# A change to a kernel

A Trainium2 kernel in raw Bass. Each change is traced through the code before it is run; then its result is given, and at the end why.

## The inputs

From the reference program:

~~~python
kernel_name = 'mk_conv_seq_d4_conv_nchw128_r2_268997'
~~~

The reference program's inputs, by name, type and shape:

~~~text
x: float32 [8, 64, 32, 32]
L0_conv_qkv_w: float32 [192, 64]
L0_conv_proj_w: float32 [64, 64]
L0_conv_attn_gn_g: float32 [64]
L0_conv_attn_gn_b: float32 [64]
L0_conv_he_dw_w: float32 [192, 1, 3, 3]
L0_conv_he_gn1_g: float32 [192]
L0_conv_he_gn1_b: float32 [192]
L0_conv_he_pw_w: float32 [192, 192]
L0_conv_he_gn2_g: float32 [192]
L0_conv_he_gn2_b: float32 [192]
L0_conv_alpha: float32 [1]
L0_conv_ffn_w1: float32 [128, 64]
L0_conv_ffn_gn1_g: float32 [128]
L0_conv_ffn_gn1_b: float32 [128]
L0_conv_ffn_w2: float32 [64, 128]
L0_conv_ffn_gn2_g: float32 [64]
L0_conv_ffn_gn2_b: float32 [64]
L1_conv_conv1_w: float32 [64, 64, 3, 3]
L1_conv_add1_w: float32 [64, 64, 3, 3]
L1_conv_bn1_g: float32 [64]
L1_conv_bn1_b: float32 [64]
L1_conv_conv2_w: float32 [64, 64, 3, 3]
L1_conv_add2_w: float32 [64, 64, 3, 3]
L1_conv_bn2_g: float32 [64]
L1_conv_bn2_b: float32 [64]
L2_conv_w1: float32 [64, 64, 3, 3]
L2_conv_w2: float32 [64, 64, 3, 3]
L2_conv_gamma1: float32 [64]
L2_conv_beta1: float32 [64]
L2_conv_mean1: float32 [64]
L2_conv_var1: float32 [64]
L2_conv_gamma2: float32 [64]
L2_conv_beta2: float32 [64]
L2_conv_mean2: float32 [64]
L2_conv_var2: float32 [64]
L3_conv_rb_w1: float32 [64, 64, 3, 3]
L3_conv_rb_b1: float32 [64]
L3_conv_rb_bn1: float32 [4, 64]
L3_conv_rb_w2: float32 [64, 64, 3, 3]
L3_conv_rb_b2: float32 [64]
L3_conv_rb_bn2: float32 [4, 64]
L3_conv_off_w: float32 [54, 64, 3, 3]
L3_conv_off_b: float32 [54]
L3_conv_dc_w: float32 [64, 64, 3, 3]
L3_conv_dc_b: float32 [64]
L3_conv_bn1: float32 [4, 64]
L3_conv_cv2_w: float32 [64, 64, 1, 1]
L3_conv_bn2: float32 [4, 64]
~~~

## The kernel

This version passes the check below. Parts that the changes do not touch are left out, as marked.

~~~python
from contextlib import ExitStack
import numpy as np
import concourse.bass as bass
from concourse import mybir
F32 = mybir.dt.float32
BF16 = mybir.dt.bfloat16
I32 = mybir.dt.int32
ALU = mybir.AluOpType
ACT = mybir.ActivationFunctionType
AX = mybir.AxisListType
ds = bass.ds
B, CH, H, W = 8, 64, 32, 32
HALVES = 2
NB = B // HALVES
PX = H * W
HP, WP = H + 2, W + 2
TAPS = 9
BANK = 512
NBANK = NB * PX // BANK
HW2 = H // 2
NTOK = HW2 * HW2
HEADS, HD = 8, 8
# ... lines 23 to 29 left out
DG = 2
CG = CH // DG
TP = H + 2
NENT = TP * TP
TILES = PX // 128
STEPS = TILES * HALVES
GK = DG * TAPS
# ... lines 37 to 105 left out
SMALL = ["ident", "mean8", "mean4", "sum8", "mean_pair", "half_nat", "half_perm", "head", "sub", "slots", "adder_out",
# ... lines 107 to 110 left out
class Stats:
# ... lines 112 to 117 left out
        self.scale, self.bias = sb(name + "_scale", [128, m]), sb(name + "_bias", [128, m])
        self.eps = None
    def dve(self, v, m, gamma, beta, eps, n=0):
        mean, dev, var, scale, bias = (t[:, 0:m] for t in (self.mean, self.dev, self.var, self.scale, self.bias))
# ... lines 122 to 151 left out
def program(nc, A, C, out):
    tables = [nc.dram_tensor(f"neighbours{b}", [HALVES * DG * NENT, 4 * CG], F32).ap() for b in range(NB)]
    outer = ExitStack()
    with outer:
        def osb(n, s, d=F32):
            return outer.enter_context(nc.sbuf_tensor(n, s, d))
        K = {n: osb("c_" + n, [128, C[n].shape[1]]) for n in SMALL}
        X = osb("X", [128, NB * PX])
        XP = osb("XP", [128, NB, HP, WP])
        PS = outer.enter_context(nc.psum_tensor("PS", [128, NBANK, BANK], F32))
# ... lines 162 to 178 left out
        def bank(k):
            return PS[:, k, :]
# ... lines 181 to 186 left out
                def sem(n):
                    if recycle:
                        recycled.append(nc.alloc_semaphore(name=f"{fn.__name__}_{n}"))
                        return recycled[-1]
                    return st.enter_context(nc.semaphore(f"{fn.__name__}_{n}"))
# ... lines 192 to 230 left out
        def attention(st, sb, sem):
            loads, vecs, ll_done, w_ps, w_sb = (sem(n) for n in ("loads", "vecs", "ll_done", "w_ps", "w_sb"))
# ... lines 233 to 255 left out
            with nc.Block() as blk:
                @blk.sync
                def _(sp):
                    def load(dst, src, done=loads):
                        sp.dma_start(dst, src).then_inc(done, 16)
# ... lines 261 to 280 left out
                    sp.wait_ge(loads, nload[0])
                @blk.scalar
                def _(a):
                    def load(dst, src):
                        a.dma_start(dst, src).then_inc(raws, 16)
# ... lines 286 to 298 left out
                    a.activation(KT[:, :, :, :].rearrange("p b t c -> p (b t c)"),
                                 PS[:, 6:8, :].rearrange("p a f -> p (a f)"), ACT.Copy).then_inc(kt_sb, 1)
                    a.wait_ge(dev_in, 1)
                    a.activation(SLOPE[:, :], row_sq[:, :], ACT.Sqrt, scale=STEP ** 2).then_inc(dev_done, 1)
# ... lines 303 to 309 left out
                def _(t):
                    t.wait_ge(loads, nload[0])
                    t.wait_ge(raws, nraw[0])
                    t.wait_ge(w_sb, 1)
# ... lines 314 to 316 left out
                    mm.then_inc(w_ps, 1)
                    t.wait_ge(w_sb, 2)
# ... lines 319 to 339 left out
                    t.wait_ge(w_sb, 2)
# ... lines 341 to 366 left out
                def _(v):
# ... lines 368 to 375 left out
                    v.drain().then_inc(w_sb, 1)
                    v.wait_ge(loads, nload[0])
# ... lines 378 to 394 left out
                    v.wait_ge(w_ps, 1)
# ... lines 396 to 401 left out
                    v.drain().then_inc(w_sb, 1)
# ... lines 403 to 467 left out
        def top_k(st, sb, sem):
            queried, s_ps, counted, aimed, signed, e_sb, cut, chosen, turned, pt_sb, o_ps, o_sb = (
                sem(n) for n in ("queried", "s_ps", "counted", "aimed", "signed", "e_sb", "cut", "chosen", "turned",
                                 "pt_sb", "o_ps", "o_sb"))
            ranked, checked, redo_in, redo_ps, ahead, zeroed, cleared, diag, dw_ps, dw_sb = (
                sem(n) for n in ("ranked", "checked", "redo_in", "redo_ps", "ahead", "zeroed", "cleared", "diag",
# ... lines 474 to 489 left out
            after = sb("after", [128, GROUPS, 4, CAND])
# ... lines 491 to 515 left out
            with nc.Block() as blk:
# ... lines 517 to 520 left out
                            g.tensor_scalar(DIAG[:, s, tap, :], K["ident"][:, :], HE[:, s, tap:tap + 1], None, ALU.mult)
# ... lines 522 to 529 left out
                def _(sp):
                    n = [0]
                    def load(dst, src):
                        sp.dma_start(dst, src).then_inc(ahead, 16)
# ... lines 534 to 561 left out
                    for table in tables:
                        for part in table.rearrange("r f -> (r f)").rearrange("(n p f) -> n p f", n=4, p=128):
                            sp.dma_start(part, zero[:, :]).then_inc(cleared, 16)
                    sp.wait_ge(ahead, n[0])
                    sp.wait_ge(cleared, 16 * 4 * NB)
# ... lines 567 to 630 left out
                def _(a):
# ... lines 632 to 639 left out
                    def count_aim(g):
# ... lines 641 to 643 left out
                        for u in range(4):
                            a.activation(sign[:, g % 2, u, :], scored(g)[:, u, :], ACT.Sign,
                                         bias=nthr[:, g % 2, u:u + 1], accum_out=over[:, g % 2, u:u + 1])
                        a.drain().then_inc(signed, 1)
                    def exponentials(g):
                        if g >= 2:
                            a.wait_ge(chosen, g - 1)
                        a.activation(flat(E[:, g % 2]), PS[:, 2 * (g % 2):2 * (g % 2) + 2, :]
                                     .rearrange("p a f -> p (a f)"), ACT.Exp, scale=float(HD) ** -0.5).then_inc(e_sb, 1)
                    def weights(g):
                        a.wait_ge(turned, g + 1)
                        if g:
                            a.wait_ge(o_ps, g)
                        a.activation(flat(PT[:, :, :]), PS[:, 4:6, :].rearrange("p a f -> p (a f)"),
                                     ACT.Copy).then_inc(pt_sb, 1)
                    def sums(g):
                        b, hh = g // 8, g % 8
                        a.wait_ge(o_ps, g + 1)
                        a.activation(SUMSj[:, b, :, hh, :], PS[:, 6, 0:4 * D1].rearrange("p (a m) -> p a m", a=2),
                                     ACT.Copy).then_inc(o_sb, 1)
                    def take_depthwise(g):
                        for s, k, tap in piece_of(g):
                            if tap == TAPS - 1:
                                a.wait_ge(dw_ps, 2 * s + k + 1)
                                a.activation(DWf[:, s, BANK * k:BANK * k + BANK], PS[:, 7, :],
                                             ACT.Copy).then_inc(dw_sb, 1)
# ... lines 670 to 687 left out
                def _(v):
# ... lines 689 to 702 left out
                    def select(g):
                        v.wait_ge(signed, g + 1)
                        v.wait_ge(e_sb, g + 1)
# ... lines 706 to 754 left out
        def top_k_exact(st, sb, sem):
# ... lines 756 to 758 left out
            stage = sb("stage", [128, 2, 2, 128])
            S = sb("S", [128, 4, NTOK])
# ... lines 761 to 770 left out
            with nc.Block() as blk:
# ... lines 772 to 778 left out
                def _(a):
                    def queries(g):
                        for par in range(2):
                            b, hh = (g >> 3), (g & 7)
                            a.activation(stage[:, par, :, :], qk_all[:, 0, ds(b * NTOK, NTOK)]
                                         .rearrange("p (t n) -> p t n", t=2), ACT.Copy,
                                         scale=K["head"][:, ds(hh * 2 + par, 1)])
                        a.drain().then_inc(staged, 1)
                    def take_scores(g):
                        a.wait_ge(s_ps, g + 1)
                        a.activation(flat(S), PS[:, 0:2, :].rearrange("p a f -> p (a f)"), ACT.Copy,
                                     scale=float(HD) ** -0.5)
# ... lines 791 to 794 left out
                    def finish(g, left):
                        a.wait_ge(p_done, g + 1)
                        a.activation(flat(EW), flat(WK), ACT.Exp)
                        a.drain().then_inc(e_done, 1)
                        a.wait_ge(pt_ps, g + 1)
                        a.activation(flat(PT), PS[:, 2:4, :].rearrange("p a f -> p (a f)"), ACT.Copy).then_inc(pt_sb, 1)
                        if left >= 1:
                            exponentials(g + 1)
                        if left >= 2:
                            a.wait_ge(s_used, g + 2)
                            take_scores(g + 2)
                        if left >= 3:
                            queries(g + 3)
                        a.wait_ge(o_ps, g + 1)
                        a.activation(SUMSf[:, ds(g * 4 * D1, 4 * D1)], PS[:, 4, 0:4 * D1], ACT.Copy)
                        a.drain()
# ... lines 811 to 888 left out
                    v.tensor_scalar(minus[:, :], K["ident"][:, :], -1.0, None, ALU.mult)
# ... lines 890 to 897 left out
        def high_bands(st, sb, sem):
            at_ps, at_sb, pr_ps, o_done = (sem(n) for n in ("at_ps", "at_sb", "pr_ps", "o_done"))
            AO = sb("AO", [128, NB * NTOK])
            Y = sb("Y", [128, NB, NTOK])
# ... lines 902 to 918 left out
            with nc.Block() as blk:
# ... lines 920 to 985 left out
                def _(a):
                    a.wait_ge(at_ps, 1)
                    a.activation(AO[:, :], PS[:, 0:2, :].rearrange("p a f -> p (a f)"), ACT.Copy).then_inc(at_sb, 1)
                    gn.act(a, 12)
                    a.wait_ge(silu_in, 1)
                    for m in range(12):
                        a.activation(act[:, m // NB, m % NB, :], dwf[:, m // NB, m % NB, :], ACT.Silu,
                                     scale=gn.scale[:, m:m + 1], bias=gn.bias[:, m:m + 1])
# ... lines 994 to 1024 left out
        def feed_forward(st, sb, sem):
# ... lines 1026 to 1031 left out
            with nc.Block() as blk:
# ... lines 1033 to 1055 left out
                def _(a):
                    for u in range(16):
                        a.wait_ge(f_ps, u + 1)
                        a.activation(f1[:, u // 8, BANK * (u % 8):BANK * (u % 8) + BANK], PS[:, u % 7, :],
                                     ACT.Copy).then_inc(f_sb, 1)
# ... lines 1061 to 1068 left out
                    for k in range(NBANK):
                        a.wait_ge(r_ps, k + 1)
                        a.activation(f2[:, BANK * k:BANK * k + BANK], PS[:, k % 7, :], ACT.Copy).then_inc(r_sb, 1)
# ... lines 1072 to 1109 left out
        def block_weights(v, dst, ps9, masks, cols=CH):
            for h in range(HALVES):
                v.tensor_scalar(dst[:, :, 64 * h:64 * h + cols], ps9, K[masks][:, h:h + 1], None, ALU.mult)
        def adder_weights(st, sb, sem):
            loads, w_ps = sem("loads"), sem("w_ps")
            total = sb("total", [128, CH])
            sign, signed = sb("sign", [128, TAPS * CH]), sb("signed", [128, TAPS, CH])
            with nc.Block() as blk:
                @blk.sync
                def _(sp):
                    sp.dma_start(sign[:, :], C["adder_sign"]).then_inc(loads, 16)
                    sp.wait_ge(loads, 16)
                @blk.gpsimd
                def _(g):
                    g.wait_ge(w_ps, 4)
# ... lines 1125 to 1127 left out
                def _(t):
                    for q in range(4):
# ... lines 1130 to 1132 left out
                        mm.then_inc(w_ps, 1)
                @blk.vector
                def _(v):
                    for q in range(4):
                        ps9 = PS[:, 2 * q:2 * q + 2, :].rearrange("p a (t o) -> p (a t) o", o=CH)[:, 0:TAPS, :]
                        v.wait_ge(w_ps, q + 1)
                        i = q // 2
                        if q % 2 == 0:
                            block_weights(v, WC[i], ps9, "half_perm" if q else "half_nat")
                            continue
                        v.tensor_copy(AW[i][:, :, :], ps9)
                        v.tensor_scalar(AN[i][:, :, :], ps9, -1.0, None, ALU.mult)
                        v.drain()
                        v.wait_ge(loads, 16)
# ... lines 1147 to 1149 left out
                        v.tensor_reduce(total[:, :], signed[:, :, :].rearrange("p t o -> p o t"), AX.X, ALU.add)
                        v.drain()
                        for h in range(HALVES):
                            v.tensor_scalar(WSUM[i][:, :].rearrange("p (j h i) -> p j h i", j=NJ, h=2)[:, :, h],
                                            total[:, :].rearrange("p (j i) -> p j i", i=NI),
                                            K["half_nat"][:, h:h + 1], None, ALU.mult)
                    v.drain()
        phase(adder_weights)
        class Quantiser:
            def __init__(self, sem, spare):
# ... lines 1160 to 1162 left out
                self.tanh, self.one_set, self.m_sb, self.m_ps, self.q_sb, self.w_ps = (
                    sem("q_" + n) for n in ("tanh", "one_set", "m_sb", "m_ps", "q_sb", "w_ps"))
# ... lines 1165 to 1171 left out
            def dve(self, v):
# ... lines 1173 to 1180 left out
                v.tensor_reduce(self.top, self.row, AX.X, ALU.max)
# ... lines 1182 to 1198 left out
            def pe_before(self, t, k):
                if k == 2:
                    t.wait_ge(self.m_sb, 1)
                    for i in range(2):
                        mm = t.matmul(PS[0:1, NBANK - 1, 64 * i:64 * i + 64], self.big[:, i:i + 1],
                                      K["ident"][0:64, 0:64], start=True, stop=True)
# ... lines 1205 to 1212 left out
            def pe_turn(self, t):
                for i in range(2):
                    for tap in range(TAPS):
                        mm = t.matmul(PS[:, 4 + 2 * i + tap // 8, 64 * (tap % 8):64 * (tap % 8) + 64],
                                      RAW2[:, i, :, tap], K["ident"][0:64, 0:64], start=True, stop=True)
                mm.then_inc(self.w_ps, 1)
            def dve_weights(self, v):
                v.wait_ge(self.w_ps, 1)
                for i, w in enumerate((W1, W2)):
                    block_weights(v, w, PS[:, 4 + 2 * i:6 + 2 * i, :].rearrange("p a (t o) -> p (a t) o", o=CH)
                                  [:, 0:TAPS, :], "half_nat")
                v.drain()
        def adder_layer(layer, src):
            def run(st, sb, sem):
                CP = sb("CP", [128, NB, HP, WP])
# ... lines 1228 to 1240 left out
                CBANK = CHUNK * PX // BANK
# ... lines 1242 to 1246 left out
                def made(ch, ty, r, engine):
                    return ty * mine[engine][-1] + (ch * 3 * mine[engine][-1] + mine[engine][r])
# ... lines 1249 to 1255 left out
                def weight(ty, tx, j, i):
                    return ds(ty * 3 * CH + (tx * CH + NI * j + i), 1)
                with nc.Block() as blk:
# ... lines 1259 to 1280 left out
                    def _(t):
                        for slot in range(SLOTS):
                            t.sem_inc(z_free[slot], 1)
                        for k in range(NBANK):
                            if quantiser:
                                quantiser.pe_before(t, k)
                            for tap in range(TAPS):
                                mm = t.matmul(bank(k), WC[layer][:, tap, :], patch(src, k, tap), start=(tap == 0),
                                              stop=(tap == TAPS - 1))
# ... lines 1290 to 1294 left out
                        for ch in range(NB // CHUNK):
                            banks = range(CBANK * ch, CBANK * ch + CBANK)
                            t.wait_ge(c_sb, CBANK * ch + CBANK)
                            for k in banks:
                                t.matmul(bank(k), WSUM[layer][:, :], ones[:, :].broadcast_to([128, BANK]),
                                         start=True, stop=False, skip_group_check=True)
                            with t.Fori(0, 3, 1) as ty:
                                for r, row in enumerate(rows):
                                    t.wait_ge(z_dve, made(ch, ty, r, "dve"))
                                    t.wait_ge(z_act, made(ch, ty, r, "act"))
                                    for k in banks:
                                        for j, (i, _, _) in enumerate(row):
                                            c = BANK * (k % CBANK)
                                            mm = t.matmul(PS[32 * j:32 * j + 32, k, :],
                                                          K["adder_out"][:, 32 * i:32 * i + 32],
                                                          Z[:, r % SLOTS, j, c:c + BANK], start=False, stop=False,
# ... lines 1311 to 1313 left out
                            for k in banks:
                                mm = t.matmul(bank(k), K["adder_x"][:, :], px_bank(BOX, k), start=False, stop=True,
                                              skip_group_check=True)
                            mm.then_inc(s_ps, 1)
                        gn.pe(t, 1, K["mean_pair"][:, :])
                        if layer:
                            t.wait_ge(normed, 1)
                            for k in range(NBANK):
                                t.matmul(bank(k), K["to_nat"][:, :], SO[:, BANK * k:BANK * k + BANK],
                                         start=True, stop=True).then_inc(nat_ps, 1)
                    @blk.scalar
                    def _(a):
# ... lines 1326 to 1328 left out
                        for k in range(NBANK):
                            a.wait_ge(c_ps, k + 1)
                            a.activation(px_bank(CP[:, :, 1:H + 1, 1:W + 1], k), bank2(k), ACT.Copy)\
                             .then_inc(c_sb, 1)
                        a.wait_ge(c_sb, NBANK)
                        for ch in range(NB // CHUNK):
                            with a.Fori(0, 3, 1) as ty:
                                for r, row in enumerate(rows):
# ... lines 1337 to 1340 left out
                                    for j, i, tx in maps:
                                        op = a.activation(z(r, j), seen(ch, ty, tx), ACT.Relu,
                                                          bias=ANf[:, weight(ty, tx, j, i)])
                                    op.then_inc(z_act, 1)
                            a.wait_ge(s_ps, ch + 1)
                            for k in range(CBANK * ch, CBANK * ch + CBANK):
                                a.activation(SO[:, BANK * k:BANK * k + BANK], bank(k), ACT.Copy).then_inc(s_sb, 1)
                        gn.act(a, 1)
                        if not layer:
                            a.wait_ge(normed, 1)
                            for b in range(NB):
                                a.activation(P2[:, b, 1:H + 1, 1:W + 1],
                                             SO[:, PX * b:PX * b + PX].rearrange("p (y x) -> p y x", y=H), ACT.Relu,
                                             scale=gn.scale[:, 0:1], bias=gn.bias[:, 0:1])
                            a.drain()
                    @blk.vector
                    def _(v):
# ... lines 1358 to 1382 left out
                        for k in range(NBANK):
                            v.wait_ge(s_sb, k + 1)
                            v.bn_stats(st6[:, k, :], SO[:, BANK * k:BANK * k + BANK])
# ... lines 1386 to 1391 left out
                        v.tensor_scalar(SO, SO, gn.scale[:, 0:1], gn.bias[:, 0:1], ALU.mult, ALU.add)
                        v.drain().then_inc(normed, 1)
                        for k in range(NBANK):
                            v.wait_ge(nat_ps, k + 1)
                            v.tensor_tensor(X[:, BANK * k:BANK * k + BANK], bank(k), X[:, BANK * k:BANK * k + BANK],
                                            ALU.add)
                        v.drain()
                        v.tensor_scalar(X[:, :], X[:, :], 0.0, None, ALU.max)
# ... lines 1400 to 1413 left out
        WB = [l3(f"WB{i}", [128, TAPS, 128]) for i in range(3)]
        INV, SHIFT = l3("INV", [128, 4]), l3("SHIFT", [128, 4])
        DC = l3("DC", [128, 5, CH])
        CV2 = l3("CV2", [128, 1, 128])
        AP = l3("AP", [128, NB, HP, WP], BF16)
        T1 = P2
        NG = STEPS * GK
# ... lines 1421 to 1427 stand in the diff
            VAL = sb("VAL", [128, 2, GK, CG])
            VT = sb("VT", [128, 2, 5, 128])
            Y = sb("Y", [128, 2, BANK])
            U = sb("U", [128, 2, BANK])
            T = sb("T", [128, PX])
            H2, OFF = sb("H2", [128, PX]), sb("OFF", [128, PX])
            HT, OT = sb("HT", [128, TILES, 128]), sb("OT", [128, TILES, 128])
            pos, low, above = sb("pos", [128, 2, NG]), sb("low", [128, 2, NG]), sb("above", [128, 2, NG])
            whole = sb("whole", [128, 2, NG], I32)
            mask = sb("mask", [128, STEPS, GK])
            IDX = sb("IDX", [128, 2, STEPS, GK], I32)
            W4 = sb("W4", [128, 2, STEPS, GK, 4])
            raw = [G[i][0:64, :, :].rearrange("p k f -> p (k f)")[:, 0:128 * TAPS].rearrange("p (c t) -> p c t", t=TAPS)
                   for i in range(3)]
            rest = G[3][0:64, :, :].rearrange("p k f -> p (k f)")
            rawdc = rest[:, 0:CH * TAPS].rearrange("p (c t) -> p c t", t=TAPS)
            dcs = rest[:, CH * TAPS:2 * CH * TAPS].rearrange("p (k c) -> p k c", c=CG)
            rawcv = rest[:, 2 * CH * TAPS:2 * CH * TAPS + 128]
            root2, root3 = sb("root2", [128, 2]), sb("root3", [128, 4])
            loads, gridded, cleared, root, rooted, split, w_ps, w_sb, scaled = (
                sem(n) for n in ("loads", "gridded", "cleared", "root", "rooted", "split", "w_ps", "w_sb", "scaled"))
            NLOAD = 16 * (1 + HALVES * (len(ws) + 1))
            quant_ps, quant_sb, acts, layer2_ps, layer2 = (
                sem(n) for n in ("quant_ps", "quant_sb", "acts", "layer2_ps", "layer2"))
            block1_ps, block1, block2_ps, block2 = (sem(n) for n in ("block1_ps", "block1", "block2_ps", "block2"))
            off_ps, off_sb, off_t_ps, off_t, h_t_ps, h_t, masked, indexed = (
                sem(n) for n in ("off_ps", "off_sb", "off_t_ps", "off_t", "h_t_ps", "h_t", "masked", "indexed"))
            stored = [sem(f"stored{b}") for b in range(NB)]
            arrived = [sem(f"arrived{i}") for i in range(RING)]
# ... lines 1457 to 1462 stand in the diff
            PREimg = PRE.rearrange("p k (y x) -> p (k y) x", x=W)
            NSTORE = 4 * 4 * HALVES * DG
            per_bank = 4 * HALVES
            def image(b):
                return slice(PX * b, PX * b + PX)
            def inner(t, b):
# ... lines 1469 to 1471 left out
            def convolve(t, w, src, b):
                for k in range(2):
                    for tap in range(TAPS):
                        mm = t.matmul(PS[:, 6 + k, :], w[:, tap, :], patch(src, 2 * b + k, tap), start=(tap == 0),
                                      stop=(tap == TAPS - 1))
                return mm
            def turn(t, src):
                for tl in range(TILES):
                    mm = t.transpose(PS[:, 6 + tl // 4, 128 * (tl % 4):128 * (tl % 4) + 128],
                                     src[:, 128 * tl:128 * tl + 128], K["ident"][:, :])
                return mm
            def stage_pe(t, b, s):
# ... lines 1484 to 1490 left out
                elif s == 2:
                    if b == 0:
                        t.wait_ge(w_sb, 1)
                    t.wait_ge(layer2, b + 1)
                    convolve(t, WB[0], XP, b).then_inc(block1_ps, 1)
                elif s == 3:
                    t.wait_ge(block1, b + 1)
                    convolve(t, WB[1], T1, b).then_inc(block2_ps, 1)
                elif s == 4:
# ... lines 1500 to 1505 stand in the diff
                    t.wait_ge(off_sb, b + 1)
                    turn(t, OFF).then_inc(off_t_ps, 1)
            def stage_act(a, b, s):
                if s == 0:
                    a.wait_ge(quant_ps, b + 1)
                    a.activation(T[:, :], PREf, ACT.Identity, scale=INV2[:, 0:1], bias=SHIFT2[:, 0:1])\
                     .then_inc(quant_sb, 1)
                elif s == 2:
                    a.wait_ge(block1_ps, b + 1)
                    a.activation(inner(T1, b), PREimg, ACT.Relu, scale=INV[:, 0:1], bias=SHIFT[:, 0:1])\
                     .then_inc(block1, 1)
                elif s == 4:
# ... lines 1518 to 1520 left out
                    a.activation(HT[:, :, :].rearrange("p t c -> p (t c)"), PREf, ACT.Copy).then_inc(h_t, 1)
                elif s == 5:
                    a.wait_ge(off_ps, b + 1)
                    a.activation(OFF[:, :], PREf, ACT.Identity, bias=BIAS3[:, 4:5]).then_inc(off_sb, 1)
                elif s == 6:
                    a.wait_ge(off_t_ps, b + 1)
                    a.activation(OT[:, :, :].rearrange("p t c -> p (t c)"), PREf, ACT.Copy)
                    a.drain().then_inc(off_t, 1)
                    a.activation(mask[:, :, :], off3[:, :, 2 * GK:3 * GK], ACT.Sigmoid).then_inc(masked, 1)
            def stage_dve(v, b, s):
# ... lines 1531 to 1538 left out
                elif s == 1:
                    v.wait_ge(layer2_ps, b + 1)
                    v.scalar_tensor_tensor(out=T[:, :], in0=PREf, scalar=INV2[:, 1:2], in1=X[:, image(b)],
# ... lines 1542 to 1549 left out
                    v.tensor_scalar(X[:, image(b)], T[:, :], 1.0 / LEVELS, None, ALU.mult)
                    v.tensor_scalar(inner(XP, b), square(T[:, :]), 1.0 / LEVELS, None, ALU.mult)
                    v.drain().then_inc(layer2, 1)
                elif s == 3:
                    v.wait_ge(block2_ps, b + 1)
                    v.scalar_tensor_tensor(out=H2[:, :], in0=PREf, scalar=INV[:, 1:2], in1=X[:, image(b)],
                                           op0=ALU.mult, op1=ALU.add)
                    v.drain()
                    v.tensor_scalar(H2[:, :], H2[:, :], SHIFT[:, 1:2], 0.0, ALU.add, ALU.max)
# ... lines 1559 to 1561 left out
                elif s == 6:
                    v.wait_ge(off_t, b + 1)
                    v.wait_ge(gridded, 48)
                    p3 = pos[:, :, :].rearrange("p a (t k) -> p a t k", k=GK)
                    for axis in range(2):
                        v.tensor_tensor(p3[:, axis], off3[:, :, axis:2 * GK:2],
                                        GR[:, axis, :].rearrange("p (t k) -> p t k", k=GK), ALU.add)
# ... lines 1569 to 1587 left out
                    v.tensor_copy(IDX[:, b % 2].rearrange("p t k -> p (t k)"), low[:, 0, :])
                    v.drain().then_inc(indexed, 1)
                    v.wait_ge(masked, b + 1)
                    mk = mask[:, :, :].rearrange("p t k -> p (t k)")
                    w4 = W4[:, b % 2].rearrange("p t k c -> p (t k) c")
                    v.tensor_tensor(above[:, 0, :], above[:, 0, :], mk, ALU.mult)
                    v.tensor_tensor(pos[:, 0, :], pos[:, 0, :], mk, ALU.mult)
# ... lines 1595 to 1637 stand in the diff
                    g.memset(AP[:, :, :, :], 0.0)
                    g.memset(WB[2][:, :, :], 0.0)
                    g.drain().then_inc(cleared, 1)
                    for th in range(NB * STEPS):
                        b, step = th // STEPS, th % STEPS
                        if step == 0:
                            g.wait_ge(indexed, b + 1)
                            g.wait_ge(stored[b], 16 * NSTORE)
                        if th >= RING:
                            g.wait_ge(used, th - RING + 1)
                        for k in range(GK):
                            g.indirect_dma_start(G[th % RING][:, k, :], None, tables[b],
                                                 bass.IndirectOffsetOnAxis(ap=IDX[:, b % 2, step, k:k + 1], axis=0))\
                             .then_inc(arrived[th % RING], 16)
                @blk.sync
                def _(sp):
                    def load(dst, src):
                        sp.dma_start(dst, src).then_inc(loads, 16)
                    load(rawdc, A["L3_conv_dc_w"].rearrange("o c ky kx -> o c (ky kx)"))
                    for h in range(HALVES):
                        for i, n in enumerate(ws):
                            load(raw[i][0:A["L3_conv_" + n].shape[0], 64 * h:64 * h + 64, :],
                                 A["L3_conv_" + n].rearrange("o c ky kx -> o c (ky kx)"))
                        load(rawcv[:, 64 * h:64 * h + 64], A["L3_conv_cv2_w"].rearrange("o c ky kx -> o (c ky kx)"))
                    for i, g in enumerate(GRIDS):
                        sp.dma_start(GR[:, i, :], C[g]).then_inc(gridded, 16)
                    sp.wait_ge(loads, NLOAD)
                    def write(b):
                        for h in range(HALVES):
                            sp.dma_start(out[NB * h + b].rearrange("c y x -> c (y x)"),
                                         X[64 * h:64 * h + 64, image(b)]).then_inc(written, 16)
                    for b in range(NB):
                        table = tables[b].rearrange("(q ey ex) (k c) -> q ey ex k c", q=HALVES * DG, ey=TP, k=4)
                        sp.wait_ge(h_t, b + 1)
                        for yr in range(4):
                            for dy in range(2):
                                for dx in range(2):
                                    first = yr - dy + 1
                                    for q in range(HALVES * DG):
                                        sp.dma_start(
                                            table[q, first:first + 29:4, 1 - dx:1 - dx + W, 2 * dy + dx, :]
                                            .rearrange("e x c -> x e c"),
                                            HT[32 * yr:32 * yr + 32, :, CG * q:CG * q + CG])\
                                          .then_inc(stored[b], 16)
                        if b:
                            sp.wait_ge(final, 2 * b)
                            write(b - 1)
                    sp.wait_ge(final, 2 * NB)
                    write(NB - 1)
                    sp.wait_ge(written, 16 * HALVES * NB)
                    for b in range(NB):
                        sp.wait_ge(stored[b], 16 * NSTORE)
# ... lines 1690 to 1700 stand in the diff
                        v.tensor_reduce(VAL[:, th % 2, :, :], gt[:, :, :].rearrange("p k (q c) -> p k c q", q=4),
# ... lines 1702 to 1718 stand in the diff
                    v.wait_ge(rooted, 1)
                    v.reciprocal(INV2[:, :], root2[:, :])
                    v.reciprocal(INV[:, :], root3[:, :])
                    v.tensor_tensor(SHIFT[:, :], BIAS3[:, 0:4], BV3[:, 2, :], ALU.subtract)
                    v.drain()
                    v.tensor_tensor(INV2[:, :], INV2[:, :], BV2[:, 0, :], ALU.mult)
                    v.tensor_tensor(INV[:, :], INV[:, :], BV3[:, 0, :], ALU.mult)
                    v.drain()
                    v.tensor_tensor(SHIFT2[:, :], INV2[:, :], BV2[:, 2, :], ALU.mult)
                    v.tensor_tensor(SHIFT[:, :], SHIFT[:, :], INV[:, :], ALU.mult)
                    v.drain()
                    v.tensor_tensor(SHIFT2[:, :], BV2[:, 1, :], SHIFT2[:, :], ALU.subtract)
                    v.tensor_tensor(SHIFT[:, :], SHIFT[:, :], BV3[:, 1, :], ALU.add)
                    v.tensor_scalar(INV2[:, 0:1], INV2[:, 0:1], 1.0 / LEVELS, None, ALU.mult)
                    v.tensor_scalar(INV2[:, 1:2], INV2[:, 1:2], 1.0 / LEVELS ** 2, None, ALU.mult)
                    v.drain().then_inc(scaled, 1)
                    v.wait_ge(loads, NLOAD)
                    for d in range(DG):
                        v.tensor_copy(dcs[:, TAPS * d:TAPS * d + TAPS, :],
# ... lines 1738 to 1744 stand in the diff
                        tl, h, k = th // 2, th % 2, th // per_bank
                        t.wait_ge(val, th + 1)
                        if th >= 2:
                            t.wait_ge(t_sb, th - 1)
                        flat = VAL[:, th % 2, :, :].rearrange("p k c -> p (k c)")
                        for c in range(5):
                            n = min(128, GK * CG - 128 * c)
                            o = 128 * c if c < 4 else 128 * (th % 2)
                            mm = t.transpose(PS[0:n, th % 2 if c < 4 else 2, o:o + 128],
                                             flat[:, 128 * c:128 * c + n], K["ident"][:, :])
# ... lines 1755 to 1792 stand in the diff
    import numpy as _np
    import concourse.bacc as _bacc
    from concourse import mybir as _mybir
    from concourse.bass_utils import run_bass_kernel_spmd as _run
    nc = _bacc.Bacc("TRN2", target_bir_lowering=False, num_devices=1)
    arrays, args, consts = {}, {}, {}
    for name, value in inputs.items():
# ... lines 1800 to 1805 left out
    out = nc.dram_tensor("out", (B, CH, H, W), F32, kind="ExternalOutput").ap()
# ... lines 1807 to 1809 left out
~~~

## The check

Each version is built for the chip and then run in the instruction-level simulator with its race detector on. The run must end, and the outputs must be finite and agree with the reference within bounds. A version can fail by a data race, a semaphore race, a deadlock, NaN or inf, wrong values, a read of memory that it has not written, or a refusal by the build. The simulator fills memory that was never written with NaN and refuses most reads of bytes that still belong to an earlier tile.

## Change 1, to the kernel above

~~~diff
--- before.py
+++ after.py
@@ -1421,7 +1421,6 @@
         GR = l3("GR", [128, 3, NG])
         def sampler(st, sb, sem):
             STAGES = 7
-            AT_STEP = {0: 0, 1: 1, 3: 2, 4: 3, 6: 4, 7: 5, 8: 6}
             RING = 4
             ws = ("rb_w1", "rb_w2", "off_w")
             G = [sb(f"G{i}", [128, GK, 4 * CG]) for i in range(RING)]
@@ -1457,6 +1456,8 @@
             used, val, t_ps, t_sb, d_ps, d_sb, leaky, e_ps, e_sb, final, written = (
                 sem(n) for n in ("used", "val", "t_ps", "t_sb", "d_ps", "d_sb", "leaky", "e_ps", "e_sb", "final",
                                  "written"))
+            valued, weighed = (sem(n) for n in ("valued", "weighed"))
+            WP = PS[:, 5, 0:GK * 4]
             off3 = OT[:, :, :].rearrange("p t (h c) -> p (t h) c", h=HALVES)
             PRE = PS[:, 6:8, :]
             PREf = PRE.rearrange("p k f -> p (k f)")
@@ -1500,6 +1501,8 @@
                     t.wait_ge(block2, b + 1)
                     turn(t, H2).then_inc(h_t_ps, 1)
                 elif s == 5:
+                    if b == 0:
+                        t.wait_ge(w_sb, 2)
                     t.wait_ge(h_t, b + 1)
                     convolve(t, WB[2], XP, b).then_inc(off_ps, 1)
                 else:
@@ -1595,43 +1598,53 @@
                     v.drain()
                     for c, (wy, wx) in enumerate(((above, above), (above, pos), (pos, above), (pos, pos))):
                         v.tensor_tensor(w4[:, :, c], wy[:, 0, :], wx[:, 1, :], ALU.mult)
-                    v.drain()
-            def weights_pe(t):
-                t.wait_ge(loads, NLOAD)
-                t.wait_ge(split, 1)
-                for i in range(3):
+                    v.drain().then_inc(valued, 1)
+            def weights_pe(t, part):
+                if part == 0:
+                    t.wait_ge(loads, NLOAD)
+                for i in ((0, 1), (2,))[part]:
                     m = A["L3_conv_" + ws[i]].shape[0]
                     for tap in range(TAPS):
-                        t.matmul(PS[:, 2 * i + tap // 8, 64 * (tap % 8):64 * (tap % 8) + m],
-                                 raw[i][0:m, :, tap], K["ident"][0:m, 0:m], start=True, stop=True)
-                t.matmul(PS[:, 1, 64:128], rawcv, K["ident"][0:64, 0:64], start=True, stop=True)
-                for c in range(5):
-                    n = min(4, GK - 4 * c) * CG
-                    mm = t.matmul(PS[0:n, 1, 128 + 64 * c:192 + 64 * c],
-                                  dcs.rearrange("o g c -> o (g c)")[:, 128 * c:128 * c + n],
-                                  K["ident"][0:64, 0:64], start=True, stop=True)
+                        mm = t.transpose(PS[:, 2 * i + tap // 8, 64 * (tap % 8):64 * (tap % 8) + m],
+                                         raw[i][0:m, :, tap], K["ident"][0:m, 0:m])
+                if part == 1:
+                    t.wait_ge(split, 1)
+                    t.transpose(PS[:, 5, 64:128], rawcv, K["ident"][0:64, 0:64])
+                    for c in range(5):
+                        n = min(4, GK - 4 * c) * CG
+                        mm = t.transpose(PS[0:n, 5, 128 + 64 * c:192 + 64 * c],
+                                         dcs.rearrange("o g c -> o (g c)")[:, 128 * c:128 * c + n],
+                                         K["ident"][0:64, 0:64])
                 mm.then_inc(w_ps, 1)
-            def weights_dve(v):
-                v.wait_ge(w_ps, 1)
-                v.wait_ge(cleared, 1)
-                for i in range(3):
+            def halved(a, dst, ps9, cols):
+                for h in range(HALVES):
+                    a.activation(dst[:, :, 64 * h:64 * h + cols], ps9, ACT.Copy, scale=K["half_nat"][:, h:h + 1])
+            def weights_act(a, part):
+                a.wait_ge(w_ps, part + 1)
+                if part:
+                    a.wait_ge(cleared, 1)
+                for i in ((0, 1), (2,))[part]:
                     m = A["L3_conv_" + ws[i]].shape[0]
-                    block_weights(v, WB[i], PS[:, 2 * i:2 * i + 2, :].rearrange("p a (t o) -> p (a t) o", o=CH)
-                                  [:, 0:TAPS, 0:m], "half_nat", m)
-                block_weights(v, CV2, PS[:, 1:2, 64:128], "half_nat")
-                v.tensor_copy(DC[:, 0:4, :], PS[:, 1, 128:384].rearrange("p (a o) -> p a o", o=CH))
-                v.tensor_copy(DC[0:64, 4, :], PS[0:64, 1, 384:448])
-                v.drain().then_inc(w_sb, 1)
-            def steps(engine, stage, weights, sample):
+                    halved(a, WB[i], PS[:, 2 * i:2 * i + 2, :].rearrange("p a (t o) -> p (a t) o", o=CH)
+                           [:, 0:TAPS, 0:m], m)
+                if part:
+                    halved(a, CV2, PS[:, 5:6, 64:128], 64)
+                    a.activation(DC[:, 0:4, :], PS[:, 5, 128:384].rearrange("p (a o) -> p a o", o=CH), ACT.Copy)
+                    a.activation(DC[0:64, 4, :], PS[0:64, 5, 384:448], ACT.Copy)
+                a.drain().then_inc(w_sb, 1)
+            def steps(engine, stage, weights, sample, finish, lag):
                 for s in range(STAGES):
                     stage(engine, 0, s)
-                    if s == 0 and weights:
-                        weights(engine)
+                    if s < 2 and weights:
+                        weights(engine, s)
                 for th in range(NB * STEPS):
                     sample(th)
-                    b, step = th // STEPS, th % STEPS
-                    if b + 1 < NB and step in AT_STEP:
-                        stage(engine, b + 1, AT_STEP[step])
+                    if th % per_bank == 0 and th:
+                        finish(th // per_bank - 1)
+                    b, s = th // STEPS, th % STEPS - lag
+                    if b + 1 < NB and s in range(STAGES):
+                        stage(engine, b + 1, s)
+                finish(NB * STEPS // per_bank - 1)
             with nc.Block() as blk:
                 @blk.gpsimd
                 def _(g):
@@ -1690,11 +1703,11 @@
                 @blk.vector
                 def _(v):
                     def sample(th):
-                        gt, w4 = G[th % RING], W4[:, (th // STEPS) % 2, th % STEPS]
+                        gt = G[th % RING]
                         v.wait_ge(arrived[th % RING], 16 * GK * (th // RING + 1))
+                        v.wait_ge(weighed, th + 1)
                         g3 = gt[:, :, :].rearrange("p k (q c) -> p (k q) c", q=4)
-                        v.tensor_tensor(g3, g3, w4.rearrange("p k q -> p (k q)").unsqueeze(2)
-                                        .broadcast_to([128, GK * 4, CG]), ALU.mult)
+                        v.tensor_tensor(g3, g3, WP.unsqueeze(2).broadcast_to([128, GK * 4, CG]), ALU.mult)
                         v.drain()
                         if th >= 2:
                             v.wait_ge(t_ps, th - 1)
@@ -1702,17 +1715,16 @@
                                         AX.X, ALU.add)
                         v.drain().then_inc(val, 1)
                         v.sem_inc(used, 1)
-                        if th % per_bank == per_bank - 1:
-                            k = th // per_bank
-                            y, u, x = Y[:, k % 2, :], U[:, k % 2, :], X[:, BANK * k:BANK * k + BANK]
-                            v.wait_ge(d_sb, k + 1)
-                            v.scalar_tensor_tensor(out=y, in0=y, scalar=0.1, in1=y, op0=ALU.mult, op1=ALU.max)
-                            v.drain().then_inc(leaky, 1)
-                            v.wait_ge(e_sb, k + 1)
-                            v.scalar_tensor_tensor(out=u, in0=u, scalar=0.1, in1=u, op0=ALU.mult, op1=ALU.max)
-                            v.drain()
-                            v.tensor_tensor(x, x, u, ALU.add)
-                            v.drain().then_inc(final, 1)
+                    def finish(k):
+                        y, u, x = Y[:, k % 2, :], U[:, k % 2, :], X[:, BANK * k:BANK * k + BANK]
+                        v.wait_ge(d_sb, k + 1)
+                        v.scalar_tensor_tensor(out=y, in0=y, scalar=0.1, in1=y, op0=ALU.mult, op1=ALU.max)
+                        v.drain().then_inc(leaky, 1)
+                        v.wait_ge(e_sb, k + 1)
+                        v.scalar_tensor_tensor(out=u, in0=u, scalar=0.1, in1=u, op0=ALU.mult, op1=ALU.max)
+                        v.drain()
+                        v.tensor_tensor(x, x, u, ALU.add)
+                        v.drain().then_inc(final, 1)
                     v.tensor_scalar(INV2[:, :], BV2[:, 3, :], 1e-5, None, ALU.add)
                     v.tensor_scalar(INV[:, :], BV3[:, 3, :], 1e-5, None, ALU.add)
                     v.drain().then_inc(root, 1)
@@ -1738,7 +1750,7 @@
                                       rawdc[:, CG * d:CG * d + CG, :].rearrange("o c k -> o k c"))
                     v.drain().then_inc(split, 1)
                     v.wait_ge(cleared, 1)
-                    steps(v, stage_dve, weights_dve, sample)
+                    steps(v, stage_dve, None, sample, finish, 1)
                 @blk.tensor
                 def _(t):
                     def sample(th):
@@ -1755,38 +1767,50 @@
                         mm.then_inc(t_ps, 1)
                         t.wait_ge(t_sb, th + 1)
                         if th % per_bank == 0 and k >= 2:
-                            t.wait_ge(d_sb, k - 1)
+                            t.wait_ge(e_sb, k - 1)
                         for c in range(5):
                             n = min(128, GK * CG - 128 * c)
                             mm = t.matmul(PS[64 * h:64 * h + 64, 3 + k % 2, 128 * (tl % 4):128 * (tl % 4) + 128],
                                           DC[0:n, c, :], VT[0:n, th % 2, c, :], start=(c == 0), stop=(c == 4))
                         if th % per_bank == per_bank - 1:
                             mm.then_inc(d_ps, 1)
-                            t.wait_ge(leaky, k + 1)
-                            t.matmul(bank(5), CV2[:, 0, :], Y[:, k % 2, :], start=True, stop=True).then_inc(e_ps, 1)
-                    steps(t, stage_pe, weights_pe, sample)
+                    def finish(k):
+                        t.wait_ge(leaky, k + 1)
+                        t.matmul(bank(3 + k % 2), CV2[:, 0, :], Y[:, k % 2, :], start=True, stop=True)\
+                            .then_inc(e_ps, 1)
+                    steps(t, stage_pe, weights_pe, sample, finish, 0)
                 @blk.scalar
                 def _(a):
                     def sample(th):
                         k = th // per_bank
+                        if th == 0:
+                            weigh(0)
                         a.wait_ge(t_ps, th + 1)
                         a.activation(VT[:, th % 2, 0:4, :], PS[:, th % 2, :].rearrange("p (a c) -> p a c", c=128),
                                      ACT.Copy)
                         a.activation(VT[0:64, th % 2, 4, :], PS[0:64, 2, 128 * (th % 2):128 * (th % 2) + 128], ACT.Copy)
                         a.drain().then_inc(t_sb, 1)
+                        if th + 1 < NB * STEPS:
+                            weigh(th + 1)
                         if th % per_bank == per_bank - 1:
                             a.wait_ge(d_ps, k + 1)
                             a.activation(Y[:, k % 2, :], bank(3 + k % 2), ACT.Identity, scale=INV[:, 2:3],
                                          bias=SHIFT[:, 2:3]).then_inc(d_sb, 1)
-                            a.wait_ge(e_ps, k + 1)
-                            a.activation(U[:, k % 2, :], bank(5), ACT.Identity, scale=INV[:, 3:4],
-                                         bias=SHIFT[:, 3:4]).then_inc(e_sb, 1)
+                    def weigh(th):
+                        b, step = th // STEPS, th % STEPS
+                        if step == 0:
+                            a.wait_ge(valued, b + 1)
+                        a.activation(WP, W4[:, b % 2, step].rearrange("p k q -> p (k q)"), ACT.Copy).then_inc(weighed, 1)
+                    def finish(k):
+                        a.wait_ge(e_ps, k + 1)
+                        a.activation(U[:, k % 2, :], bank(3 + k % 2), ACT.Identity, scale=INV[:, 3:4],
+                                     bias=SHIFT[:, 3:4]).then_inc(e_sb, 1)
                     a.wait_ge(root, 1)
                     a.activation(root2[:, :], INV2[:, :], ACT.Sqrt)
                     a.activation(root3[:, :], INV[:, :], ACT.Sqrt)
                     a.drain().then_inc(rooted, 1)
                     a.wait_ge(scaled, 1)
-                    steps(a, stage_act, None, sample)
+                    steps(a, stage_act, weights_act, sample, finish, 1)
         phase(sampler)
         lay3.close()
 def kernel(**inputs):
~~~

### Trace

1. Hunks in order.
 - AT_STEP is removed.
 - Semaphores `valued` and `weighed` are added, with `WP = PS[:, 5, 0:GK * 4]`, which is 72 fp32 of bank 5.
 - PE stage 5 waits `w_sb` 2 at b == 0.
 - DVE stage 6 ends with an increment of `valued`.
 - The weight setup is split in two parts. PE uses transposes, and evacuation moves from DVE to ACT. CV2 and DC scratch moves from bank 1 to bank 5.
 - `steps` gains `finish` and `lag`.
 - The DVE sample multiplies by WP instead of W4.
 - The bank tail becomes `finish(k)`, run one sample late. The second matmul goes to `bank(3 + k % 2)` instead of bank 5.
 - The PE bank reuse wait becomes `e_sb`.
 - ACT gains `weigh`.

 Constants: TILES = 8, STEPS = 16, GK = 18, NB = 4, per_bank = 8, 64 samples and 8 banks.

2. Weight layout.
 - Part 0 covers i = 0, 1. Taps 0–7 go to banks 0 and 2, and tap 8 goes to banks 1 and 3.
 - Part 1 has taps 0–7 of i = 2 in bank 4 and tap 8 in bank 5, columns 0 to m.
 - rawcv takes bank 5 columns 64:128. The five DC pieces take 128:448, the last with n = min(4, 18-16)*32 = 64 partitions.
 - Nothing overlaps if m ≤ 64, and 64-column tap slots already require that.
 - ACT reads only `0:m`, 64:128, 128:384 and `PS[0:64, 5, 384:448]`, all of which were written. DC rows 64–127 of piece 4 stay unwritten, and the sample reads `DC[0:n, c, :]` with n = 64. That closes it.

3. Are the transposes legal? `raw[i][0:m, :, tap]` is [m,128] and the identity is [m,m], so the output is [128,m], fp32 to fp32. The Trainium skill's PSUM page says a transpose writes the input dtype uncast, and its warning about paired slots concerns 1- and 2-byte elements only. No accumulation group shares these banks at that time. The value equals the old product with the identity.

4. Order of the weights.
 - PE part 0 waits `loads`. Part 1 also waits `split`, which DVE raises before its `steps`, so it cannot depend on the weights.
 - ACT waits `w_ps` 1, then 2. Part 1 also waits `cleared`, which follows the gpsimd memset of WB[2]. WB[0] and WB[1] are written full width (two times 64 columns), so they need no memset.
 - PE stage 2 waits `w_sb` 1 (WB[0], WB[1]), and stage 5 waits `w_sb` 2 (WB[2], CV2, DC).
 - Could ACT part 0, reading banks 0–3, collide with PE? Meanwhile PE is in stage 1 (banks 6, 7) or part 1 (banks 4, 5), then stage 2 (banks 6, 7). Sample 0 writes bank 0 only after `val`, which follows `weighed`, which follows both ACT parts. No collision.
 - `raw` aliases G. The first gather waits `indexed` 1, which follows DVE stage 6, `off_t`, and ACT after part 1. Closed.

5. The operands of `halved`: an ACT Copy with a [128,1] fp32 scale, the same form that `queries` uses with `K["head"]`, here from PSUM to SBUF. Shapes are [128,9,m] to [128,9,m], and [128,1,64] for CV2. ACT may read PSUM.

6. WP is single-buffered. Can `weigh(th+1)` overwrite it under the DVE read of sample th?
 - ACT runs `weigh(th + 1)` after `a.wait_ge(t_ps, th + 1)`.
 - That needs PE past `t.wait_ge(val, th + 1)`, and DVE increments `val` after the multiply, a drain and the reduce.
 - So at th = 0, WP(1) is written only after DVE finished with WP(0). For th = 62 the last weigh is 63, and th = 63 is stopped by the `th + 1 < NB * STEPS` test.
 - DVE waits `weighed` th+1: weigh(0) gives 1, and weigh(63) gives 64. The counts agree.

7. Who else touches bank 5? After part 1, PE writes banks 0, 1, 2 (transposes), 3/4 (DC and CV2) and 6/7 (stages). The old `bank(5)` matmul is gone. ACT's own earlier bank 5 reads are followed by `a.drain()`. DVE and ACT alternate by semaphore, so the same-bank collision that the skill's PSUM page warns of cannot arise.

8. The multiply has one PSUM input and one SBUF input, writing SBUF. The page allows at most one PSUM tensor input for VectorE, and there is one. The broadcast is [128,72,32], matching g3.

9. W4 lifetime.
 - Batch b is read by `weigh` of th = 16b to 16b+15.
 - `valued` b+1 is awaited at step 0. For batch 1, weigh(16) is in ACT sample 15, and DVE did stage 6 of b = 1 at th = 7 (lag 1).
 - DVE overwrites the same half for b = 2 at th = 23, having waited `weighed` 24, so weighs 0–15 are complete. Closed.

10. Stage progress in a middle trip, batch 0 preparing b = 1, with PE at lag 0 and ACT and DVE at lag 1.
 - th = 0: PE stage 0.
 - th = 1: ACT stage 0 needs only that, and DVE stage 0 can follow.
 - th = 2: PE stage 2 waits `layer2`, which DVE gives after its own sample 2. That sample needs weighed 3 from ACT sample 2-1.
 - th = 3: PE stage 3 waits ACT stage 2. ACT reaches it after t_ps 4, already issued by PE sample 3.
 - th = 4, 5, 6: the same pattern with DVE stage 3, ACT stage 4, ACT stage 5.
 - th = 7: ACT does VT, weigh(8) and Y, then stage 6; DVE sample 7 is done, and DVE stage 6 waits `off_t` and `masked`.

 Could weigh be stuck behind a stage? In the printed lines each ACT stage waits on a PE stage issued at the previous th. No cycle is found. The waits in stage 0 and stage 1 are partly left out, but they are unchanged.

11. `finish` by hand.
 - th = 8: all engines do sample 8 first. DVE finish(0) waits d_sb 1 (ACT sample 7) and gives leaky 1. PE finish(0) writes bank 3 and gives e_ps 1. ACT finish(0) writes U and gives e_sb 1. DVE then gives final 1.
 - th = 16: PE sample 16 waits e_sb 1, already given, before writing bank 3. Then finish(1) uses bank 4.
 - th = 56: k = 7 waits e_sb 6, from finish(5) at th = 48.
 - After th = 63, finish(7) runs on each engine, so final reaches 8.

12. Bank 3/4 hazards. PE finish(k) overwrites bank 3 + k % 2 only after leaky k+1, which follows d_sb k+1, ACT's completed read. Sample 8(k+1) writes the other bank. The bank is next used by k+2, which waits `e_sb` ≥ k+1, the completed ACT read in finish(k). The changed wait matches the changed bank.

13. Y and U. ACT writes Y[k%2] at sample 8k+7, after its own finish(k-2) waited e_ps, so PE has read the old Y and DVE finished it before leaky. U[k%2] is rewritten after e_ps k+1, which descends from leaky k+1, after DVE's drain of finish(k-2). Both are ordered.

14. Output. SP waits `final` 2b, which now arrives at th = 16b. For b = 1 it writes image 0 and then needs h_t 3, made at th = 21. This later final does not delay any needed table store into a cycle, since finish(1) at th = 16 depends on no store for batch 2. X banks 2b and 2b+1 are not touched by preparation of b+1.

15. Weighing. No fault was found. The riskiest new access is the single-buffered WP write by ACT while DVE reads, closed by `a.wait_ge(t_ps, th + 1)` ahead of `weigh(th + 1)`. The next is the reuse of banks 3/4, closed by `t.wait_ge(e_sb, k - 1)`. The forecast is a pass, with a residue for left-out stage lines.

Verdict before the run: it passes the check (chance of passing: 88 in 100).

### Result

The version passed the check. It also gave the right result on a Trainium2 chip.

## Why change 1 passed

A near version failed with a data race:

~~~text
PsumBankConflict: PSUM bank conflict (core 0): PE WRITE(PS) and the earlier Activation READ(PS) both use PSUM bank 1, partitions 0-31, and nothing orders them: the earlier instruction is Activation instruction #1454 and engine PE is only synchronized with Activation instructions through #1452.
Prior Instruction I-21724 : ACT Activation out=[dt.float32@WB0_set+64:[[1152, 128], [128, 9], [1, 64]]] in=[dt.float32@PS_set:[[4096, 128], [1, 576]], 0, dt.float32@c_half_nat_set+1:[[2, 128], [1, 1]], 0] func=ActivationFunctionType.Copy 
[cut]
~~~

From that version to this one:

~~~diff
--- before.py
+++ after.py
@@ -1610,8 +1610,8 @@
                 if part == 1:
                     t.wait_ge(split, 1)
-                    t.transpose(PS[:, 1, 64:128], rawcv, K["ident"][0:64, 0:64])
+                    t.transpose(PS[:, 5, 64:128], rawcv, K["ident"][0:64, 0:64])
                     for c in range(5):
                         n = min(4, GK - 4 * c) * CG
-                        mm = t.transpose(PS[0:n, 1, 128 + 64 * c:192 + 64 * c],
+                        mm = t.transpose(PS[0:n, 5, 128 + 64 * c:192 + 64 * c],
                                          dcs.rearrange("o g c -> o (g c)")[:, 128 * c:128 * c + n],
                                          K["ident"][0:64, 0:64])
@@ -1629,7 +1629,7 @@
                            [:, 0:TAPS, 0:m], m)
                 if part:
-                    halved(a, CV2, PS[:, 1:2, 64:128], 64)
-                    a.activation(DC[:, 0:4, :], PS[:, 1, 128:384].rearrange("p (a o) -> p a o", o=CH), ACT.Copy)
-                    a.activation(DC[0:64, 4, :], PS[0:64, 1, 384:448], ACT.Copy)
+                    halved(a, CV2, PS[:, 5:6, 64:128], 64)
+                    a.activation(DC[:, 0:4, :], PS[:, 5, 128:384].rearrange("p (a o) -> p a o", o=CH), ACT.Copy)
+                    a.activation(DC[0:64, 4, :], PS[0:64, 5, 384:448], ACT.Copy)
                 a.drain().then_inc(w_sb, 1)
             def steps(engine, stage, weights, sample, finish, lag):
~~~

The easiest place to break was the two-part weight setup. PE part 1 waits only for `split`, and part 0's `loads` wait comes earlier. Neither orders it behind ACT part 0, which may still be reading.

ACT part 0 reads `PS[:, 2 * i:2 * i + 2, :]` for i = 0 and 1. Its 9 × 64 = 576 columns per matrix run 64 columns into banks 1 and 3. Part 1 must therefore avoid banks 0 to 3. It does: `off_w` fills bank 4 and the first columns of bank 5, and `t.transpose(PS[:, 5, 64:128], rawcv, ...)` and the five `dcs` pieces take bank 5, columns 64 to 448.

The near version put those pieces in bank 1. Its message names the Activation read: `WB0_set+64` with `[1, 576]`, the second half of `halved` for WB[0]. The PE operand is cut off; it is likely the `rawcv` transpose or a `dcs` piece. Their columns never overlap the read's. The conflict is by bank, as the message says; the Trainium skill's PSUM page makes it bank × 32-partition quadrant, disjoint columns included.

Bank 5 is then safe. ACT part 1 waits `a.wait_ge(w_ps, part + 1)`, PE writes bank 5 no more in the printed lines, and `weigh` comes after `a.drain()`. The near version on a chip: not run; that page predicts `PSUM_COLLISION` if the two accesses overlap in time.

The trace in hindsight. Step 4 decided it: it asked whether ACT part 0 on banks 0–3 could meet PE and placed part 1 in banks 4 and 5, the exact separation the near version lacked. Step 2 supplied the column map, and steps 6 and 12 closed the WP and bank 3/4 reuse. Step 4's banks for PE stage 1 and step 10's waits in stages 0 and 1 rest on left-out lines; the pass shows no conflict or deadlock there in the runs made. The trace named no fault.

To carry over. When weight setup is split so that PE can issue a second part while ACT still evacuates the first, list the PSUM banks of every read of the first part, including a ninth tap that spills into the next bank. Then check that the second part's writes avoid those banks or wait, even where columns are disjoint.
